# Projected rows kept in PSUM for the vector engine to read directly, with PSUM banks re-divided and the PE, ScalarE and VectorE handshakes rewritten

A Trainium2 kernel in raw Bass, reviewed for correctness before it was run.

## The reference

~~~python
import numpy as np
import jax
import jax.numpy as jnp
def _softmax(x, axis=-1):
    return jax.nn.softmax(x, axis=axis)
def _gelu(x):
    return jax.nn.gelu(x, approximate=True)
def _silu(x):
    return jax.nn.silu(x)
def _sigmoid(x):
    return jax.nn.sigmoid(x)
def _layernorm(x, axis=-1, eps=1e-05):
    m = jnp.mean(x, axis=axis, keepdims=True)
    v = jnp.var(x, axis=axis, keepdims=True)
    return (x - m) / jnp.sqrt(v + eps)
def _scatter_add(tgt, idx, src, axis=0):
    return tgt.at[idx].add(src)
def _segment_sum(src, seg, n):
    return jax.ops.segment_sum(src, seg, n)
kernel_name = 'mk_rec_standalone_d1_rec_r8_e301df'
def setup_inputs(seed: int=0):
    np.random.seed(seed)
    _w = jnp.asarray
    def _rec_inputs():
        import jax
        import jax.numpy as jnp
        _rk = jax.random.key(seed)
        r_x = -0.000392918 + 0.999932 * jax.random.normal(jax.random.fold_in(_rk, 1), (2048, 32, 64), jnp.float32)
        return r_x
    r_x = _rec_inputs()
    def _L0_rec_setup():
        import jax, jax.numpy as jnp
        import numpy as np
        B, F, E = (1024, 32, 64)
        key = jax.random.key(seed)
        k1, k2 = jax.random.split(key)
        x = jax.random.normal(k1, (B, F, E), dtype=jnp.float32)
        W = jax.random.normal(k2, (E, E), dtype=jnp.float32) * (1.0 / np.sqrt(E))
        return {'x': x, 'W': W}
    _L0_rec_all = _L0_rec_setup()
    _L0_rec_in = {k: v for k, v in _L0_rec_all.items() if k in ('W',)}
    del _L0_rec_all
    return {'r_x': r_x, 'L0_rec_W': _L0_rec_in['W']}
def reference(r_x, L0_rec_W):
    import jax
    import jax.numpy as jnp
    def _L0_rec_ref(x, W):
        import jax, jax.numpy as jnp
        import numpy as np
        B, F, E = (1024, 32, 64)
        f = x.shape[1]
        i_idx, j_idx = jnp.triu_indices(f, k=1)
        xw = jnp.einsum('bfe,ed->bfd', x, W)
        return xw[:, i_idx, :] * x[:, j_idx, :]
    y = _L0_rec_ref(r_x, L0_rec_W)
    return y
_drawn_inputs = setup_inputs
def setup_inputs(seed=0):
    import zlib
    import numpy as np
    out = dict(_drawn_inputs(seed))
    spreads = {}
    factors = {}
    for name, (base, spread) in spreads.items():
        noise = np.random.default_rng([zlib.crc32(name.encode()), seed]).standard_normal(out[name].shape)
        drawn = base * np.exp(spread * noise) if base else spread * noise
        out[name] = jnp.asarray(drawn.astype(out[name].dtype))
    for name, factor in factors.items():
        out[name] = (out[name] * factor).astype(out[name].dtype)
    return out
~~~

## The kernel before

This version passed the check below.

~~~python
from contextlib import ExitStack
import concourse.bass as bass
from concourse import mybir
ALU = mybir.AluOpType
F32 = mybir.dt.float32
LANES = 128
ROWS = 4
XBUFS = 2
GROUP = 8
FIRST = 4
CUTS = (0, 165, 330, 496)
CHUNKS = len(CUTS) - 1
ALIGN = 256
def pair_pieces(F):
    chunks = [[] for _ in range(CHUNKS)]
    at = 0
    for i in range(F - 1):
        j = i + 1
        while j < F:
            c = next(c for c in range(CHUNKS) if at < CUTS[c + 1])
            n = min(F - j, CUTS[c + 1] - at)
            chunks[c].append((i, j, n, at - CUTS[c]))
            at += n
            j += n
    return chunks
def pairwise_interaction_kernel(nc: bass.Bass, x: bass.AP, W: bass.AP, out: bass.AP):
    B, F, E = x.shape
    PAIRS = F * (F - 1) // 2
    TILES = B // LANES
    LOADS = TILES // ROWS
    GROUPS = F // GROUP
    PAIRED = GROUP // 2
    SLOT = max(CUTS[c + 1] - CUTS[c] for c in range(CHUNKS))
    chunks = pair_pieces(F)
    assert B % (LANES * ROWS) == 0 and CUTS[-1] == PAIRS
    assert 2 * E == LANES and F % GROUP == 0 and GROUP == 2 * FIRST and PAIRED * LANES == 512
    x_loads = x.rearrange("(g p r) f e -> g p r f e", p=LANES, r=ROWS)
    out_tiles = out.rearrange("(g p r) q e -> g r p (q e)", p=LANES, r=ROWS)
    with ExitStack() as ctx:
        def sb(name, shape):
            return ctx.enter_context(nc.sbuf_tensor(name, shape, F32))
        def psum(name, shape):
            return ctx.enter_context(nc.psum_tensor(name, shape, F32))
        def sem(name):
            return ctx.enter_context(nc.semaphore(name))
        skew = -(-nc.sbuf_base // 32) * 32 % ALIGN
        if skew:
            sb("skew", [LANES, (ALIGN - skew) // 4])
        x_sb = [sb(f"x_sb{n}", [LANES, ROWS, F, E]) for n in range(XBUFS)]
        xw_first = [sb(f"xw_first{n}", [LANES, GROUP, E]) for n in range(2)]
        xw_rest = sb("xw_rest", [LANES, F - GROUP, E])
        out_ring = [sb(f"out_ring{n}", [LANES, SLOT * E]) for n in range(CHUNKS)]
        W_sb = sb("W_sb", [LANES, E])
        identity = sb("identity", [LANES, LANES])
        xT_sb = [sb(f"xT_sb{n}", [LANES, PAIRED, LANES]) for n in range(2)]
        xwT_sb = [sb(f"xwT_sb{n}", [LANES, PAIRED, LANES]) for n in range(2)]
        xT_ps = [psum(f"xT_ps{n}", [LANES, PAIRED, LANES]) for n in range(2)]
        xwT_ps = [[psum(f"xwT_ps{n}_{odd}", [LANES, PAIRED, LANES]) for odd in range(2)] for n in range(2)]
        xw_ps = [psum(f"xw_ps{n}", [LANES, GROUP, E]) for n in range(2)]
        W_landed = [sem(f"W_landed{odd}") for odd in range(2)]
        identity_zeroed = sem("identity_zeroed")
        identity_ready = sem("identity_ready")
        x_landed = [[sem(f"x_landed{n}_{r}") for r in range(ROWS if n == 0 else 1)] for n in range(LOADS)]
        transposed = sem("transposed")
        xT_copied = sem("xT_copied")
        first_projected = sem("first_projected")
        projected = [sem(f"projected{odd}") for odd in range(2)]
        xwT_copied = sem("xwT_copied")
        turned_back = sem("turned_back")
        xw_copied = sem("xw_copied")
        chunk_ready = sem("chunk_ready")
        stored = [sem(f"stored{n}") for n in range(CHUNKS)]
        block = ctx.enter_context(nc.Block())
        @block.gpsimd
        def _(pool):
            nc.gpsimd.memset(identity[:], 0.0).then_inc(identity_zeroed, 1)
            pool.wait_ge(identity_zeroed, 1)
            nc.gpsimd.affine_select(out=identity[:], in_=identity[:], compare_op=ALU.not_equal, fill=1.0,
                                    base=0, pattern=[[-1, LANES]], channel_multiplier=1).then_inc(identity_ready, 1)
        @block.sync
        def _(sp):
            for r in range(ROWS):
                sp.dma_start(x_sb[0][:, r], x_loads[0, :, r]).then_inc(x_landed[0][r], 16)
                if r == 0:
                    sp.dma_start(W_sb[E:, :], W).then_inc(W_landed[1], 16)
            for g in range(1, XBUFS):
                sp.dma_start(x_sb[g][:], x_loads[g]).then_inc(x_landed[g][0], 16)
            for t in range(TILES):
                g, r = divmod(t, ROWS)
                for c in range(CHUNKS):
                    sp.wait_ge(chunk_ready, t * CHUNKS + c + 1)
                    q0, q1 = CUTS[c], CUTS[c + 1]
                    sp.dma_start(out_tiles[g, r, :, q0 * E:q1 * E],
                                 out_ring[c][:, 0:(q1 - q0) * E]).then_inc(stored[c], 16)
            for slot in range(CHUNKS):
                sp.wait_ge(stored[slot], 16 * TILES)
        groups = [(t, g) for t in range(TILES) for g in range(GROUPS)][1:]
        def xw_of(t, g):
            return xw_first[t % 2][:] if g == 0 else xw_rest[:, (g - 1) * GROUP:g * GROUP, :]
        @block.tensor
        def _(pe):
            def transpose_pairs(t, f, n, to):
                load, r = divmod(t, ROWS)
                buf = load % XBUFS
                if f == 0 and r < len(x_landed[load]):
                    pe.wait_ge(x_landed[load][r], 16)
                for m in range(n):
                    two = x_sb[buf][:, r, f + 2 * m:f + 2 * m + 2, :].rearrange("p f e -> p (f e)")
                    last = nc.tensor.transpose(to[:, m, :], two, identity[:])
                last.then_inc(transposed, 1)
            def project_first(half):
                pe.wait_ge(xT_copied, half + 1)
                for m in range(FIRST // 2):
                    for odd in range(2):
                        rows = slice(odd * E, (odd + 1) * E)
                        last = nc.tensor.matmul(xwT_ps[half][odd][:, m, 0:E], xT_sb[half][rows, m, :],
                                                W_sb[rows, :], start=True, stop=True)
                last.then_inc(first_projected, 1)
            def transpose_group(s):
                t, g = groups[s]
                pe.wait_ge(xT_copied, s + 1)
                transpose_pairs(t, g * GROUP, PAIRED, xT_ps[s % 2])
            def project_group(s):
                pe.wait_ge(xT_copied, s + 3)
                if s < 2:
                    pe.wait_ge(xw_copied, s + 1)
                else:
                    pe.wait_ge(xwT_copied, s - 1)
                for odd in range(2):
                    rows = slice(odd * E, (odd + 1) * E)
                    nc.tensor.matmul(xwT_ps[s % 2][odd][rows, :, :], W_sb[rows, :], xT_sb[s % 2][rows, :, :],
                                     start=True, stop=True).then_inc(projected[odd], 1)
            def turn_back_group(s):
                pe.wait_ge(xwT_copied, s + 1)
                if s >= 2:
                    pe.wait_ge(xw_copied, s + 1)
                for m in range(PAIRED):
                    two = xw_ps[s % 2][:, 2 * m:2 * m + 2, :].rearrange("p f e -> p (f e)")
                    last = nc.tensor.transpose(two, xwT_sb[s % 2][:, m, :], identity[:])
                last.then_inc(turned_back, 1)
            pe.wait_ge(identity_ready, 1)
            for half in range(2):
                transpose_pairs(0, half * FIRST, FIRST // 2, xT_ps[half])
            for odd in range(2):
                pe.wait_ge(W_landed[odd], 16)
            for half in range(2):
                project_first(half)
            transpose_group(0)
            for s in range(len(groups)):
                if s + 1 < len(groups):
                    transpose_group(s + 1)
                project_group(s)
                if s > 0:
                    turn_back_group(s - 1)
            turn_back_group(len(groups) - 1)
        @block.scalar
        def _(act):
            def copy_first(half):
                act.wait_ge(first_projected, half + 1)
                for odd in range(2):
                    last = nc.scalar.copy(xw_first[0][:, half * FIRST + odd:(half + 1) * FIRST:2, :],
                                          xwT_ps[half][odd][:, 0:FIRST // 2, 0:E])
                last.then_inc(xw_copied, 1)
            def copy_xT(s):
                act.wait_ge(transposed, s + 3)
                nc.scalar.copy(xT_sb[s % 2][:], xT_ps[s % 2][:]).then_inc(xT_copied, 1)
            def copy_xwT(s):
                for odd in range(2):
                    rows = slice(odd * E, (odd + 1) * E)
                    act.wait_ge(projected[odd], s + 1)
                    last = nc.scalar.copy(xwT_sb[s % 2][rows, :, :], xwT_ps[s % 2][odd][rows, :, :])
                last.then_inc(xwT_copied, 1)
            def copy_xw(s):
                t, g = groups[s]
                if g == 1 and t > 0:
                    act.wait_ge(chunk_ready, t * CHUNKS)
                    done, r = divmod(t - 1, ROWS)
                    if r == ROWS - 1 and done + XBUFS < LOADS:
                        act.dma_start(x_sb[done % XBUFS][:], x_loads[done + XBUFS]).then_inc(
                            x_landed[done + XBUFS][0], 16)
                act.wait_ge(turned_back, s + 1)
                nc.scalar.copy(xw_of(t, g), xw_ps[s % 2][:]).then_inc(xw_copied, 1)
            act.dma_start(W_sb[0:E, :], W).then_inc(W_landed[0], 16)
            for half in range(2):
                act.wait_ge(transposed, half + 1)
                nc.scalar.copy(xT_sb[half][:, 0:FIRST // 2, :], xT_ps[half][:, 0:FIRST // 2, :]).then_inc(xT_copied, 1)
            for half in range(2):
                copy_first(half)
            copy_xT(0)
            for s in range(len(groups)):
                if s + 1 < len(groups):
                    copy_xT(s + 1)
                copy_xwT(s)
                if s > 0:
                    copy_xw(s - 1)
            copy_xw(len(groups) - 1)
        @block.vector
        def _(dve):
            for t in range(TILES):
                load, r = divmod(t, ROWS)
                buf = load % XBUFS
                for c in range(CHUNKS):
                    if t > 0:
                        dve.wait_ge(stored[c], 16 * t)
                    slot = out_ring[c][:].rearrange("p (q e) -> p q e", e=E)
                    for i, j, n, place in chunks[c]:
                        if i == 0 and r < len(x_landed[load]):
                            dve.wait_ge(x_landed[load][r], 16)
                        if j == i + 1 and t == 0 and i in (0, FIRST):
                            dve.wait_ge(xw_copied, i // FIRST + 1)
                        elif j == i + 1 and i % GROUP == 0:
                            dve.wait_ge(xw_copied, t * GROUPS + i // GROUP + 2)
                        one = xw_of(t, i // GROUP)[:, i % GROUP:i % GROUP + 1, :]
                        last = nc.vector.tensor_tensor(
                            slot[:, place:place + n, :], one.to_broadcast([LANES, n, E]),
                            x_sb[buf][:, r, j:j + n, :], ALU.mult)
                    last.then_inc(chunk_ready, 1)
def kernel(r_x, L0_rec_W):
    import numpy as _np
    import concourse.bacc as _bacc
    from concourse import mybir as _mybir
    from concourse.bass_utils import run_bass_kernel_spmd as _run
    nc = _bacc.Bacc("TRN2", target_bir_lowering=False, num_devices=1)
    arrays, args = {}, []
    for name, a in (("x", r_x), ("W", L0_rec_W)):
        a = _np.ascontiguousarray(a)
        arrays[f"in_{name}_dram"] = a
        args.append(nc.dram_tensor(f"in_{name}_dram", a.shape, _mybir.dt.from_np(a.dtype), kind="ExternalInput").ap())
    batch, features, width = arrays["in_x_dram"].shape
    out = nc.dram_tensor("out_dram", (batch, features * (features - 1) // 2, width), _mybir.dt.float32,
                         kind="ExternalOutput").ap()
    pairwise_interaction_kernel(nc, *args, out)
    r = _run(nc, [arrays], core_ids=[0])
    return r.results[0]["out_dram"]
~~~

## The change

The version drops the ScalarE copy of each projected group from PSUM to SBUF, so that VectorE multiplies straight out of the bank that the turn-back transposes fill. To make room in eight banks, the transpose buffer shrinks to one bank and the projection buffers to two. The projected rows get five banks: two alternating for group 0 and one each for groups 1 to 3. PE now holds back a turn-back until VectorE has finished with the bank, and the later x loads move into a small `reload` step on the ScalarE queue.

~~~diff
--- before.py
+++ after.py
@@ -46,18 +46,17 @@
         skew = -(-nc.sbuf_base // 32) * 32 % ALIGN
         if skew:
             sb("skew", [LANES, (ALIGN - skew) // 4])
         x_sb = [sb(f"x_sb{n}", [LANES, ROWS, F, E]) for n in range(XBUFS)]
-        xw_first = [sb(f"xw_first{n}", [LANES, GROUP, E]) for n in range(2)]
-        xw_rest = sb("xw_rest", [LANES, F - GROUP, E])
         out_ring = [sb(f"out_ring{n}", [LANES, SLOT * E]) for n in range(CHUNKS)]
         W_sb = sb("W_sb", [LANES, E])
         identity = sb("identity", [LANES, LANES])
         xT_sb = [sb(f"xT_sb{n}", [LANES, PAIRED, LANES]) for n in range(2)]
         xwT_sb = [sb(f"xwT_sb{n}", [LANES, PAIRED, LANES]) for n in range(2)]
-        xT_ps = [psum(f"xT_ps{n}", [LANES, PAIRED, LANES]) for n in range(2)]
-        xwT_ps = [[psum(f"xwT_ps{n}_{odd}", [LANES, PAIRED, LANES]) for odd in range(2)] for n in range(2)]
-        xw_ps = [psum(f"xw_ps{n}", [LANES, GROUP, E]) for n in range(2)]
+        xT_ps = psum("xT_ps", [LANES, PAIRED, LANES])
+        xwT_ps = [psum(f"xwT_ps{odd}", [LANES, PAIRED, LANES]) for odd in range(2)]
+        xw_first = [psum(f"xw_first{n}", [LANES, GROUP, E]) for n in range(2)]
+        xw_rest = [psum(f"xw_rest{n}", [LANES, GROUP, E]) for n in range(1, GROUPS)]
         W_landed = [sem(f"W_landed{odd}") for odd in range(2)]
         identity_zeroed = sem("identity_zeroed")
         identity_ready = sem("identity_ready")
         x_landed = [[sem(f"x_landed{n}_{r}") for r in range(ROWS if n == 0 else 1)] for n in range(LOADS)]
@@ -65,10 +64,10 @@
         xT_copied = sem("xT_copied")
         first_projected = sem("first_projected")
         projected = [sem(f"projected{odd}") for odd in range(2)]
         xwT_copied = sem("xwT_copied")
+        first_copied = sem("first_copied")
         turned_back = sem("turned_back")
-        xw_copied = sem("xw_copied")
         chunk_ready = sem("chunk_ready")
         stored = [sem(f"stored{n}") for n in range(CHUNKS)]
         block = ctx.enter_context(nc.Block())
         @block.gpsimd
@@ -95,53 +94,63 @@
             for slot in range(CHUNKS):
                 sp.wait_ge(stored[slot], 16 * TILES)
         groups = [(t, g) for t in range(TILES) for g in range(GROUPS)][1:]
         def xw_of(t, g):
-            return xw_first[t % 2][:] if g == 0 else xw_rest[:, (g - 1) * GROUP:g * GROUP, :]
+            return xw_first[t % 2] if g == 0 else xw_rest[g - 1]
+        def xw_row(t, i):
+            bank = xw_first[1] if t == 0 and FIRST <= i < GROUP else xw_of(t, i // GROUP)
+            return bank[:, i % GROUP:i % GROUP + 1, :]
         @block.tensor
         def _(pe):
-            def transpose_pairs(t, f, n, to):
+            def transpose_pairs(t, f, n):
                 load, r = divmod(t, ROWS)
                 buf = load % XBUFS
                 if f == 0 and r < len(x_landed[load]):
                     pe.wait_ge(x_landed[load][r], 16)
                 for m in range(n):
                     two = x_sb[buf][:, r, f + 2 * m:f + 2 * m + 2, :].rearrange("p f e -> p (f e)")
-                    last = nc.tensor.transpose(to[:, m, :], two, identity[:])
+                    last = nc.tensor.transpose(xT_ps[:, m, :], two, identity[:])
                 last.then_inc(transposed, 1)
             def project_first(half):
                 pe.wait_ge(xT_copied, half + 1)
+                if half > 0:
+                    pe.wait_ge(first_copied, half)
                 for m in range(FIRST // 2):
                     for odd in range(2):
                         rows = slice(odd * E, (odd + 1) * E)
-                        last = nc.tensor.matmul(xwT_ps[half][odd][:, m, 0:E], xT_sb[half][rows, m, :],
-                                                W_sb[rows, :], start=True, stop=True)
+                        last = nc.tensor.matmul(xwT_ps[odd][:, m, 0:E], xT_sb[half][rows, m, :], W_sb[rows, :],
+                                                start=True, stop=True)
                 last.then_inc(first_projected, 1)
             def transpose_group(s):
                 t, g = groups[s]
-                pe.wait_ge(xT_copied, s + 1)
-                transpose_pairs(t, g * GROUP, PAIRED, xT_ps[s % 2])
+                pe.wait_ge(xT_copied, s + 2)
+                transpose_pairs(t, g * GROUP, PAIRED)
             def project_group(s):
                 pe.wait_ge(xT_copied, s + 3)
-                if s < 2:
-                    pe.wait_ge(xw_copied, s + 1)
+                if s == 0:
+                    pe.wait_ge(first_copied, 2)
                 else:
-                    pe.wait_ge(xwT_copied, s - 1)
+                    pe.wait_ge(xwT_copied, s)
                 for odd in range(2):
                     rows = slice(odd * E, (odd + 1) * E)
-                    nc.tensor.matmul(xwT_ps[s % 2][odd][rows, :, :], W_sb[rows, :], xT_sb[s % 2][rows, :, :],
+                    nc.tensor.matmul(xwT_ps[odd][rows, :, :], W_sb[rows, :], xT_sb[s % 2][rows, :, :],
                                      start=True, stop=True).then_inc(projected[odd], 1)
             def turn_back_group(s):
+                t, g = groups[s]
                 pe.wait_ge(xwT_copied, s + 1)
-                if s >= 2:
-                    pe.wait_ge(xw_copied, s + 1)
+                if g == 1 and t > 0:
+                    pe.wait_ge(chunk_ready, t * CHUNKS)
+                elif g == 0 and t == 1:
+                    pe.wait_ge(chunk_ready, 2)
                 for m in range(PAIRED):
-                    two = xw_ps[s % 2][:, 2 * m:2 * m + 2, :].rearrange("p f e -> p (f e)")
+                    two = xw_of(t, g)[:, 2 * m:2 * m + 2, :].rearrange("p f e -> p (f e)")
                     last = nc.tensor.transpose(two, xwT_sb[s % 2][:, m, :], identity[:])
                 last.then_inc(turned_back, 1)
             pe.wait_ge(identity_ready, 1)
             for half in range(2):
-                transpose_pairs(0, half * FIRST, FIRST // 2, xT_ps[half])
+                if half > 0:
+                    pe.wait_ge(xT_copied, half)
+                transpose_pairs(0, half * FIRST, FIRST // 2)
             for odd in range(2):
                 pe.wait_ge(W_landed[odd], 16)
             for half in range(2):
                 project_first(half)
@@ -157,44 +166,44 @@
         def _(act):
             def copy_first(half):
                 act.wait_ge(first_projected, half + 1)
                 for odd in range(2):
-                    last = nc.scalar.copy(xw_first[0][:, half * FIRST + odd:(half + 1) * FIRST:2, :],
-                                          xwT_ps[half][odd][:, 0:FIRST // 2, 0:E])
-                last.then_inc(xw_copied, 1)
+                    last = nc.scalar.copy(xw_first[half][:, half * FIRST + odd:(half + 1) * FIRST:2, :],
+                                          xwT_ps[odd][:, 0:FIRST // 2, 0:E])
+                last.then_inc(first_copied, 1)
             def copy_xT(s):
                 act.wait_ge(transposed, s + 3)
-                nc.scalar.copy(xT_sb[s % 2][:], xT_ps[s % 2][:]).then_inc(xT_copied, 1)
+                if s >= 2:
+                    for odd in range(2):
+                        act.wait_ge(projected[odd], s - 1)
+                else:
+                    act.wait_ge(first_projected, s + 1)
+                nc.scalar.copy(xT_sb[s % 2][:], xT_ps[:]).then_inc(xT_copied, 1)
             def copy_xwT(s):
+                if s >= 2:
+                    act.wait_ge(turned_back, s - 1)
                 for odd in range(2):
                     rows = slice(odd * E, (odd + 1) * E)
                     act.wait_ge(projected[odd], s + 1)
-                    last = nc.scalar.copy(xwT_sb[s % 2][rows, :, :], xwT_ps[s % 2][odd][rows, :, :])
+                    last = nc.scalar.copy(xwT_sb[s % 2][rows, :, :], xwT_ps[odd][rows, :, :])
                 last.then_inc(xwT_copied, 1)
-            def copy_xw(s):
-                t, g = groups[s]
-                if g == 1 and t > 0:
-                    act.wait_ge(chunk_ready, t * CHUNKS)
-                    done, r = divmod(t - 1, ROWS)
-                    if r == ROWS - 1 and done + XBUFS < LOADS:
-                        act.dma_start(x_sb[done % XBUFS][:], x_loads[done + XBUFS]).then_inc(
-                            x_landed[done + XBUFS][0], 16)
-                act.wait_ge(turned_back, s + 1)
-                nc.scalar.copy(xw_of(t, g), xw_ps[s % 2][:]).then_inc(xw_copied, 1)
+            def reload(load):
+                act.wait_ge(chunk_ready, (load - XBUFS + 1) * ROWS * CHUNKS)
+                act.dma_start(x_sb[load % XBUFS][:], x_loads[load]).then_inc(x_landed[load][0], 16)
             act.dma_start(W_sb[0:E, :], W).then_inc(W_landed[0], 16)
             for half in range(2):
                 act.wait_ge(transposed, half + 1)
-                nc.scalar.copy(xT_sb[half][:, 0:FIRST // 2, :], xT_ps[half][:, 0:FIRST // 2, :]).then_inc(xT_copied, 1)
+                nc.scalar.copy(xT_sb[half][:, 0:FIRST // 2, :], xT_ps[:, 0:FIRST // 2, :]).then_inc(xT_copied, 1)
             for half in range(2):
                 copy_first(half)
             copy_xT(0)
             for s in range(len(groups)):
                 if s + 1 < len(groups):
                     copy_xT(s + 1)
                 copy_xwT(s)
-                if s > 0:
-                    copy_xw(s - 1)
-            copy_xw(len(groups) - 1)
+                t, g = groups[s]
+                if g == 3 and t > 0 and t % ROWS == 0 and t // ROWS + XBUFS - 1 < LOADS:
+                    reload(t // ROWS + XBUFS - 1)
         @block.vector
         def _(dve):
             for t in range(TILES):
                 load, r = divmod(t, ROWS)
@@ -206,12 +215,12 @@
                     for i, j, n, place in chunks[c]:
                         if i == 0 and r < len(x_landed[load]):
                             dve.wait_ge(x_landed[load][r], 16)
                         if j == i + 1 and t == 0 and i in (0, FIRST):
-                            dve.wait_ge(xw_copied, i // FIRST + 1)
+                            dve.wait_ge(first_copied, i // FIRST + 1)
                         elif j == i + 1 and i % GROUP == 0:
-                            dve.wait_ge(xw_copied, t * GROUPS + i // GROUP + 2)
-                        one = xw_of(t, i // GROUP)[:, i % GROUP:i % GROUP + 1, :]
+                            dve.wait_ge(turned_back, t * GROUPS + i // GROUP)
+                        one = xw_row(t, i)
                         last = nc.vector.tensor_tensor(
                             slot[:, place:place + n, :], one.to_broadcast([LANES, n, E]),
                             x_sb[buf][:, r, j:j + n, :], ALU.mult)
                     last.then_inc(chunk_ready, 1)
~~~

## The check

The check is the build for the chip, then a run in the instruction-level simulator with its race detector on. The run must end, and the outputs must be finite and agree with the reference within bounds. The ways it can end:

A. it passes
B. a data race: two accesses to the same memory (SBUF, PSUM or DRAM) that nothing orders, a PSUM bank conflict among them
C. a semaphore race: a wait that different increments can meet, or an increment or clear that is not ordered with a wait and can change what the wait sees
D. deadlock or hang: instructions wait on each other for ever, whether the build finds the cycle, the simulator stops, or the run times out
E. NaN or inf turns up in an output or on the way
F. wrong values: finite, but they differ from the reference by more than the check allows
G. a read of memory that was never written or still holds another tile's data, or an access out of bounds
H. the build refuses the kernel: no space, an operand or instruction that the hardware rules do not allow, or a check of the builder such as low-precision accumulation
I. the chip stops the program with an error

## The review, before the run

Sizes: B=2048 gives TILES=16, LOADS=4 and GROUPS=4. `groups` has 63 entries, with s = 4t+g-1.

**Space.** Each PSUM tensor is 512 fp32, exactly one 2 KiB bank. The count is `xT_ps` 1, `xwT_ps` 2, `xw_first` 2 and `xw_rest` 3, so 8 banks. SBUF use only shrinks.

**`xw_first`, the least trusted place.** In tile 0 ScalarE writes rows 0–3 into bank 0 and rows 4–7 into bank 1. `xw_row` picks `xw_first[1]` for `FIRST <= i < GROUP`, and the index `i % GROUP` matches the slice `half * FIRST + odd`. VectorE therefore reads bank 0 while ScalarE writes bank 1.
- Tile 1 turns group 0 back into bank 1, guarded by `pe.wait_ge(chunk_ready, 2)`. Row 7 ends at pair 219 and chunk 1 ends at 329, so two chunks cover rows 4–7.
- For t ≥ 2 the last reader of `xw_first[t%2]` is tile t-2. There is no wait at that call, but PE already passed `chunk_ready >= 3(t-1)` at (t-1, 1), which covers tiles 0 to t-2.

**`xw_rest`.** At (t,1), t>0, PE waits `chunk_ready >= 3t`, so every reader in tile t-1 is done. Groups 2 and 3 follow in PE order. VectorE waits `turned_back >= 4t+g`. Turn-back s raises it to s+1 = 4t+g, so the count is exact. In tile 0 rows 0 and 4 wait `first_copied` 1 and 2, and row 8 waits `turned_back` 1.

**`xT_ps`, one bank.** The second first-half transpose waits `xT_copied` 1. `transpose_group(s)` waits s+2, which is the two half copies plus copies 0 to s-1. PE cannot write while ScalarE reads.

**`xwT_ps`.**
- `project_first(1)` waits `first_copied` 1 and `project_group(0)` waits 2.
- Later projections wait `xwT_copied >= s`, so copy s-1 is done.
- The two row halves write different banks.

**`xT_sb` and `xwT_sb`.** `copy_xT(s)` waits for both `projected` counts at s-1, or `first_projected` for s<2. `copy_xwT(s)` waits `turned_back >= s-1`, so turn-back s-2 has finished reading its slot.

**Deadlock.**
- PE iteration s needs `copy_xT(s)` and `copy_xwT(s-1)`, both in ScalarE iteration s-1. Those need at most `project_group(s-1)` and turn-back s-3, so no cycle forms.
- The wait at (t,1) needs tile t-1 finished. That tile asks for `turned_back` 4t-1, already issued.
- For (1,0), chunk 1 needs only group 1, turned back at s=0.
- The last VectorE wait is 63, and 63 turn-backs occur.

**Reload.** It fires at (4,3) for load 2, waiting `chunk_ready` 12, and at (8,3) for load 3, waiting 24. These mean tiles 0–3 and 0–7 are multiplied. ScalarE has by then waited on `transposed` counts past PE's last read of that x buffer. `copy_xwT(18)` already waited for turn-back 16, which itself waited for 12, so the wait cannot block progress. Tile 8 is the first user of load 2.

**Semaphores.** Each compute semaphore has one incrementing engine, and nothing is cleared. Each `x_landed` is used by one DMA. Each `stored[c]` has one store in flight, because VectorE waits `16 * t` before refilling the slot.

**Operands.** VectorE takes one PSUM and one SBUF input, inside the limit on the Trainium skill's PSUM page. ScalarE may read and write PSUM, and all elements are fp32. GpSimd and DMA touch no PSUM.

**Uninitialised reads and written-bits.** Only rows 0–3 of bank 0 and 4–7 of bank 1 are read in tile 0, and those are written. The projections use `start=True`. The four transposes per bank fill disjoint columns, as in the passing version, and nothing accumulates.

**Numerics.** The arithmetic is the same with one exact fp32 copy fewer.

The bank split at tiles 0 and 1 was the strongest suspicion, and `chunk_ready` 2 closes it.

A 90%, B 4%, C 1%, D 1.5%, E 0.5%, F 1%, G 0.5%, H 1%, I 0.5%

Forecast: A.

## The result

The version passed the check. It also gave the right result on a Trainium2 chip.

## An earlier try

An earlier version of this change failed with a data race:

~~~text
PsumBankConflict: PSUM bank conflict (core 0): Activation WRITE(xw_first0) and the earlier DVE READ(xw_first0) both use PSUM bank 3, partitions 0-31, and nothing orders them: the earlier instruction is DVE instruction #4 and engine Activation is only synchronized with DVE instructions through #0. Two engines may not access one 2048-byte PSUM bank within the same 32-partition quadrant at the same time, reads included and whether or not their bytes overlap (here partitions 0-127 on DVE and 0-127 on Activation): the bank is one single-ported RAM per partition and the hardware does not arbitrate. On trn2 the NEFF runs to completion and NRT reports TRAINIUM_NC_ERROR_TYPE_PSUM_COLLISION (NRT_EXEC_COMPLETED_WITH_ERR, code 1004), a colliding read can return corrupted data and a colliding Activation or DVE write is mostly dropped; measured for every pairing of a PE write, an Activation read or write and a DVE read or write in one block, clean across quadrants and across banks. Order the two with a semaphore wait, or put them on different banks. (neuron-cc's scheduler fences such pairs, in a pass concourse does not run; Tile serializes the accesses to each PSUM bank.)
[cut]
~~~

From that version to this one:

~~~diff
--- before.py
+++ after.py
@@ -96,6 +96,9 @@
         groups = [(t, g) for t in range(TILES) for g in range(GROUPS)][1:]
         def xw_of(t, g):
             return xw_first[t % 2] if g == 0 else xw_rest[g - 1]
+        def xw_row(t, i):
+            bank = xw_first[1] if t == 0 and FIRST <= i < GROUP else xw_of(t, i // GROUP)
+            return bank[:, i % GROUP:i % GROUP + 1, :]
         @block.tensor
         def _(pe):
             def transpose_pairs(t, f, n):
@@ -136,6 +139,8 @@
                 pe.wait_ge(xwT_copied, s + 1)
                 if g == 1 and t > 0:
                     pe.wait_ge(chunk_ready, t * CHUNKS)
+                elif g == 0 and t == 1:
+                    pe.wait_ge(chunk_ready, 2)
                 for m in range(PAIRED):
                     two = xw_of(t, g)[:, 2 * m:2 * m + 2, :].rearrange("p f e -> p (f e)")
                     last = nc.tensor.transpose(two, xwT_sb[s % 2][:, m, :], identity[:])
@@ -162,7 +167,7 @@
             def copy_first(half):
                 act.wait_ge(first_projected, half + 1)
                 for odd in range(2):
-                    last = nc.scalar.copy(xw_first[0][:, half * FIRST + odd:(half + 1) * FIRST:2, :],
+                    last = nc.scalar.copy(xw_first[half][:, half * FIRST + odd:(half + 1) * FIRST:2, :],
                                           xwT_ps[odd][:, 0:FIRST // 2, 0:E])
                 last.then_inc(first_copied, 1)
             def copy_xT(s):
@@ -214,7 +219,7 @@
                             dve.wait_ge(first_copied, i // FIRST + 1)
                         elif j == i + 1 and i % GROUP == 0:
                             dve.wait_ge(turned_back, t * GROUPS + i // GROUP)
-                        one = xw_of(t, i // GROUP)[:, i % GROUP:i % GROUP + 1, :]
+                        one = xw_row(t, i)
                         last = nc.vector.tensor_tensor(
                             slot[:, place:place + n, :], one.to_broadcast([LANES, n, E]),
                             x_sb[buf][:, r, j:j + n, :], ALU.mult)
~~~

## Why

The change moves the projected rows out of SBUF, where disjoint bytes are enough, into PSUM. There the unit of conflict is a 2 KiB bank within a 32-partition quadrant. The projected rows span all 128 partitions, so every hand-over of them has to be ordered, or split, by whole bank.

**The group 0 rows of tile 0.** `first_copied` 1 lets VectorE start on rows 0–3 while ScalarE still has rows 4–7 to write. The earlier try put both halves in `xw_first[0]` and failed with "Activation WRITE(xw_first0) and the earlier DVE READ(xw_first0) both use PSUM bank 3". The bytes were different rows, and the message says that does not matter. This version writes `xw_first[half]`, and `xw_row` sends rows 4–7 of tile 0 to `xw_first[1]`. The writer and the reader now use different banks.

**The price of that split.** In the earlier try `xw_first[1]` was fresh when tile 1 turned group 0 back. Now VectorE may still be reading rows 4–7 there. The same edit adds `pe.wait_ge(chunk_ready, 2)` for `g == 0 and t == 1`.
- Rows 0–7 hold 8·31 − 28 = 220 pairs, so the last is pair 219. Chunk 1 ends at pair 329, so two chunks cover them.
- Row 5 covers pairs 145–170 and crosses the cut at 165. A wait for 1 would leave rows 5–7 still to be read (that slip was not run).
- The wait can be met. Chunk 1 reads no row past group 1, whose rows end at pair 375, and group 1 of tile 0 is turn-back 0, earlier in PE order than turn-back 3 for (1,0).

**Later uses of `xw_first`.** The turn-back of (t,0) with t ≥ 2 has no wait of its own on VectorE. It relies on PE having passed `pe.wait_ge(chunk_ready, t * CHUNKS)` at (t-1, 1), which means 3(t-1) chunks, or tiles 0 to t-2. The last reader of `xw_first[t % 2]` is tile t-2. With a single bank for group 0 this earlier wait would be one tile short (not run).

**`xw_rest`.** Groups 1 to 3 have a bank each. The (t,1) wait for 3t chunks frees all three at once, because groups 2 and 3 follow in PE order. On the read side, turn-back s raises `turned_back` to s+1 = 4t+g, exactly what VectorE waits for.

**The banks cut from two to one.** `transpose_group` now waits `xT_copied` s+2 and, for s ≥ 1, `project_group` waits `xwT_copied` s. Both counts include the copy that read the bank last. The old values, s+1 and s-1, would let PE write beside ScalarE's read of the same bank (not run).

**The removed copy.** `copy_xw` also carried ScalarE's `turned_back` wait and the x reload. The new `act.wait_ge(turned_back, s - 1)` states the order again for `xwT_sb`. PE's program order also gives it, since `project_group(s)` follows turn-back s-2. The reload of load 2 waits for 12 chunks and that of load 3 for 24. It comes after `copy_xT(19)` or `copy_xT(35)`, whose `transposed` counts lie beyond PE's last read of the old x tiles.

**What the evidence does not settle.** The earlier try shows that the shared bank fails. The split and the `chunk_ready` 2 wait came in one edit, so no run shows the split without the wait. Whether the explicit waits before the copies into `xT_sb` and `xwT_sb` are needed was not run either. No timing is shown.

## On a chip

The chip run gave the right result, so for this version that question is closed on the run reported. The Trainium skill's PSUM page says the hardware neither arbitrates nor stalls on a bank collision, and that a read near the edge of the overlap can go wrong without the error being raised. A single correct run would therefore not prove the ordering; that rests on the race detector's pass and on the waits in the code.

## The review in hindsight

The forecast was right. The deciding step was to treat the two halves of tile 0's group 0 as two banks: "VectorE therefore reads bank 0 while ScalarE writes bank 1." That is exactly the pair the earlier try failed on. The review then followed the split to its cost, the reuse of bank 1 by tile 1, and closed it with numbers: "Row 7 ends at pair 219 and chunk 1 ends at 329".

It also found that (t,0) for t ≥ 2 has no wait on VectorE at the call, and named the earlier PE wait that covers it.

Two steps are stated briefly. The deadlock paragraph says ScalarE's copies "need at most `project_group(s-1)` and turn-back s-3", and does not name `transpose_group(s)`, on which `copy_xT(s)` also waits. That transpose comes before `project_group(s-1)` in PE iteration s-1, so the bound covers it and the conclusion stands. The claim that chunk 1 needs only group 1 came without its number: group 1's rows end at pair 375, past 329.

## What to carry to other kernels

When a buffer moves from SBUF to PSUM, recheck every early hand-over: a reader released on one half while another engine writes the other half is a conflict if both halves lie in one bank and share a 32-partition quadrant. If the halves are split over two banks, find the next writer of the second bank, because a bank that used to be fresh now has a reader to wait for. When a double buffer becomes single, raise the wait that guards its reuse so that it counts the last copy out.
